# A change to a kernel

A Trainium2 kernel in raw Bass. Each change is traced through the code before it is run; then its result is given, and at the end why.

## The inputs

From the reference program:

~~~python
kernel_name = 'mk_seq_postln_d1_jaxref_r4_970e31'
~~~

The reference program's inputs, by name, type and shape:

~~~text
L0_attn_x: float32 [4, 1024, 256]
L0_attn_Wq: float32 [256, 16, 64]
L0_attn_bq: float32 [16, 64]
L0_attn_Wk: float32 [256, 16, 64]
L0_attn_bk: float32 [16, 64]
L0_attn_Wv: float32 [256, 16, 64]
L0_attn_bv: float32 [16, 64]
L0_attn_Wo: float32 [16, 64, 256]
L0_attn_bo: float32 [256]
L0_ffn_w_ln1: float32 [256]
L0_ffn_w_ln2: float32 [256]
L0_ffn_W_kvd: float32 [256, 64]
L0_ffn_W_qd: float32 [256, 64]
L0_ffn_W_ku: float32 [64, 128]
L0_ffn_W_qu: float32 [64, 128]
L0_ffn_W_vu: float32 [64, 256]
L0_ffn_W_ropeq: float32 [64, 128]
L0_ffn_W_ropek: float32 [256, 128]
L0_ffn_W_o: float32 [256, 256]
L0_ffn_Wg_s: float32 [256, 256]
L0_ffn_Wu_s: float32 [256, 256]
L0_ffn_Wd_s: float32 [256, 256]
L0_ffn_Wg_r: float32 [7, 256, 256]
L0_ffn_Wu_r: float32 [7, 256, 256]
L0_ffn_Wd_r: float32 [7, 256, 256]
L0_ffn_W_router: float32 [256, 7]
L0_ffn_routing_bias: float32 [7]
~~~

## The kernel

This version passes the check below. Parts that the changes do not touch are left out, as marked.

~~~python
from collections import namedtuple
from contextlib import ExitStack
import concourse.bass as bass
import concourse.mybir as mybir
import numpy as np
ALU = mybir.AluOpType
ACT = mybir.ActivationFunctionType
AX = mybir.AxisListType
F32 = mybir.dt.float32
BF16 = mybir.dt.bfloat16
F32R = mybir.dt.float32r
P = 128
U32, I32 = mybir.dt.uint32, mybir.dt.int32
B, S, D = 4, 1024, 256
DC = D // P
ST = S // P
HALF = 512
NH = S // HALF
HEADS, HD = 16, 64
PAIRS = HEADS * HD // P
LN_EPS = 1e-5
Z_EPS = 1e-6
DMA = 16
def linear_attention(nc, x, Wq, bq, Wk, bk, Wv, bv, Wo, bo, x1):
# ... lines 25 to 40 left out
    with ExitStack() as ctx:
# ... lines 42 to 45 left out
        def sem(name):
            return ctx.enter_context(nc.semaphore(name))
# ... lines 48 to 50 left out
        ident = sb("ident1", [P, P])
# ... lines 52 to 91 left out
        const_ready, pick_step = sem("const_ready"), sem("pick_step")
# ... lines 93 to 110 left out
        def _(sp):
# ... lines 112 to 117 left out
            for dst, v, landed in ((bq_c, bq, q_in), (bv_c, bv, o_in)):
                sp.dma_start(dst[:], v.rearrange("(a b) m -> (b m) a", b=2),
                             allow_slow_non_contiguous=True).then_inc(landed, DMA)
# ... lines 121 to 136 left out
        def _(pool):
            pool.memset(ident[:], 0.0).then_inc(const_ready, 1)
# ... lines 139 to 153 left out
            for part in range(2):
                for i in range(2):
                    cols = pick[:, :, :, HD * i:HD * i + HD]
                    pool.wait_ge(pick_step, 6 + 2 * part + i)
# ... lines 158 to 160 left out
            def batch(b, last):
                pool.wait_ge(r_in, b * DMA + DMA)
                pool.tensor_tensor(res[:], res[:], bo_b[:].unsqueeze(1).broadcast_to([P, ST, D]),
                                   ALU.add).then_inc(r_ready, 1)
                pool.wait_ge(mv_ready, b * ST + ST)
                pool.tensor_tensor(ve[:], mv[:, :, 1], eps[:], ALU.add).then_inc(rs_step, 1)
# ... lines 167 to 172 left out
        def _(act):
            act.sem_inc(q_free, 2)
            def k_exp(b):
                for n in range(KN):
                    act.wait_ge(a_used, b * AN + (TK + n + 1))
                    nc.scalar.activation(ke[:, n % 4, :], ku[:, n % 4, :], ACT.Exp, bias=neg1[:]).then_inc(e_ready, 1)
                    if isinstance(b, int) and b == 0 and n == KN // 2:
                        act.wait_ge(q_in, 2 * DMA)
                        nc.scalar.copy(wq_hi[:], wq).then_inc(w_hi_ready, 1)
            act.wait_ge(k_in, 2 * DMA)
            nc.scalar.copy(wk_hi[:], wk).then_inc(w_hi_ready, 1)
# ... lines 184 to 187 left out
            def batch(b, last):
# ... lines 189 to 195 left out
                for s in range(STEPS):
# ... lines 197 to 201 left out
                    if 0 <= s - 2 < PAIRS:
# ... lines 203 to 205 left out
                        nc.scalar.copy(kvT[HD:P, p % 2, HD:P], psV[HD:P, HD:P]).then_inc(kvt_ready, 1)
                act.wait_ge(x_used, b * XN + (XP + X_OF[("kx", PAIRS - 1)] + 1))
                flat = ksb[:].rearrange("p a h -> p (a h)")
                for i in range(2):
                    rows = slice(HD * i, HD * i + HD)
                    for first in (i, HEADS + i):
                        nc.scalar.copy(flat[rows, first:first + 34 * (PAIRS - 1) + 1:34], kx[rows, :, D]).then_inc(ksb_ready, 1)
# ... lines 213 to 218 left out
        def _(dve):
            dve.sem_inc(qe_free, 4)
            def turned_x(b):
                for n in range(TK):
                    dve.wait_ge(a_ready, b * AN + (n + 1))
                    cols, src = slice(n * 256, (n + 1) * 256), psA[n % 2][:].rearrange("p (c t) -> p c t", c=DC)
                    dve.tensor_copy(xT_hi[:, :, cols], src).then_inc(xh_ready, 1)
                    dve.wait_ge(xh_ready, b * TK + (n + 1))
                    dve.tensor_tensor(xT_lo[:, :, cols], src, xT_hi[:, :, cols], ALU.subtract).then_inc(a_used, 1)
            turned_x(0)
            dve.wait_ge(k_in, 2 * DMA)
            dve.tensor_scalar(bk1[:], bk1[:], 1.0, None, ALU.add).then_inc(bias_ready, 1)
            dve.wait_ge(w_hi_ready, 1)
            dve.tensor_tensor(wk_lo[:], wk, wk_hi[:], ALU.subtract).then_inc(w_lo_ready, 1)
            dve.wait_ge(bias_ready, 1)
            def other_weights():
                dve.wait_ge(w_hi_ready, 2)
                dve.tensor_tensor(wq_lo[:], wq, wq_hi[:], ALU.subtract).then_inc(w_lo_ready, 1)
                dve.tensor_scalar(bq1_c[:], bq_c[:], 1.0, None, ALU.add).then_inc(bias_ready, 1)
                dve.wait_ge(o_in, 4 * DMA)
                dve.wait_ge(const_ready, 9)
                for i in range(2):
                    rows = slice(HD * i, HD * i + HD)
                    dve.tensor_copy(bvr[rows, :, HD * i:HD * i + HD],
                                    bv_c[rows, :].unsqueeze(2).broadcast_to([HD, PAIRS, HD])).then_inc(bias_ready, 1)
            def scale_q(b, n):
                half, p = n // PAIRS, n % PAIRS
                cols = qf[:, p, half * HALF:(half + 1) * HALF]
                dve.wait_ge(zb_ready, b * KN + (n + 1))
                dve.tensor_tensor(cols, cols, psQ[n % 2][:], ALU.mult).then_inc(scaled, 1)
            def k_features(b, z_of=None):
# ... lines 250 to 256 left out
                for n in range(KN):
# ... lines 258 to 260 left out
                    cols = slice((n % NH) * HALF, (n % NH + 1) * HALF)
                    dve.tensor_tensor(ku[:, n % 4, :], psA[(TK + n) % 2][:], bk1[:, cols], ALU.add).then_inc(a_used, 1)
# ... lines 263 to 273 left out
            def batch(b, last):
                for n in range(KN):
                    p, half = n // NH, n % NH
# ... lines 277 to 279 left out
                for i, (what, p) in enumerate(ring_x[:2 * PAIRS]):
# ... lines 281 to 283 left out
                    else:
                        dve.scalar_tensor_tensor(mm[:, p, :], bvwo[:, p, :], kx[:, p, D:XW], psX[i % 2][:, 0:D],
                                                 ALU.mult, ALU.add).then_inc(x_used, 1)
# ... lines 287 to 290 left out
                dve.tensor_scalar(den[:], psV[:, 0:HALF // 2], Z_EPS, None, ALU.add).then_inc(z_step, 1)
# ... lines 292 to 296 left out
                dve.scalar_tensor_tensor(zc[:], z_hi[:].bitcast(F32), lo_rows[:], z[:], ALU.mult, ALU.add).then_inc(zc_ready, 1)
# ... lines 298 to 306 left out
                for t in range(ST + 2):
                    if t < ST:
                        i = X_OF[("out", t)]
                        dve.wait_ge(x_ready, b * XN + (XP + i + 1))
                        dve.tensor_tensor(h[:, t, :], psX[i % 2][:, 0:D], res[:, t, :], ALU.add).then_inc(x_used, 1)
# ... lines 312 to 330 left out
        def _(pe):
# ... lines 332 to 348 left out
            def spread_z(b, n):
                half, p = n // PAIRS, n % PAIRS
# ... lines 351 to 358 left out
            def k_product(b, z_of=None):
                for n in range(KN):
                    s, half = n // NH, n % NH
                    pe.wait_ge(a_used, b * AN + max(TK + n - 1, TK if n == 0 else 0))
                    tok, cols = slice(s * P, (s + 1) * P), slice(half * HALF, (half + 1) * HALF)
                    product(psA[(TK + n) % 2][:], lambda c: xT_hi[:, c, tok], lambda c: xT_lo[:, c, tok],
                            lambda c: wk_hi[:, c, cols], lambda c: wk_lo[:, c, cols]).then_inc(a_ready, 1)
# ... lines 366 to 376 left out
            def batch(b, last_batch):
                for n in range(KN):
                    p, half = n // NH, n % NH
# ... lines 380 to 448 left out
QK_ROWS = 96
RMS_EPS = 1e-5
VW = 32
Latent = namedtuple("Latent", "sync gpsimd scalar vector tensor act_rel dve_rel l_ready")
Softmax = namedtuple("Softmax", "sync gpsimd scalar vector tensor load_first prepare")
def latent_projections(nc, x1, w_ln1, W_kvd, W_qd, W_ku, W_qu, W_vu, W_ropeq, W_ropek, rope, qp, kp, v_dram, ctx, ring_ctx, spare):
# ... lines 455 to 460 left out
    def sem(name):
        return ctx.enter_context(nc.semaphore("lp_" + name))
    ident = sb("ident2", [P, P])
# ... lines 464 to 470 left out
    cos, sin = sb("cos", [P, S]), sb("sin", [P, S])
    xin, xn = sb("xin", [P, ST, D]), sb("xn", [P, ST, D])
    ssq, rms, rn = sb("ssq", [P, ST]), sb("rms", [P, ST]), sb("rn", [P, ST])
    inv_d, half, eps = sb("inv_d", [P, ST]), sb("half", [P, ST]), sb("eps2", [P, ST])
    xT = sb("xnT", [P, DC, S])
    lat = sb("lat", [P, S])
    rot = sb("rot", [P, 2, S])
    r1 = spare[:, 0:2].rearrange("p a h t -> p (a h t)").rearrange("p (j s) -> p j s", s=S)
    t1, t2 = (spare[:, 2, 2 * i:2 * i + 2].rearrange("p h t -> p (h t)") for i in range(2))
    part = sb("part", [P, 4, 3, S], BF16)
    vs = sb("vs", [P, NG, ST, GH, VW])
    ring = [ring_ctx.enter_context(nc.psum_tensor(f"lp_ps{i}", [P, S], F32)) for i in range(4)]
# ... lines 483 to 485 left out
    const_ready, w_ready = sem("const2_ready"), sem("w2_ready")
# ... lines 487 to 490 left out
    def sync(sp, early):
# ... lines 492 to 496 left out
        for i, (rows, w) in enumerate(((slice(0, LAT), W_ku), (slice(LAT, P), W_qu), (slice(LAT, P), W_ropeq))):
# ... lines 498 to 500 left out
        for i, table in enumerate((cos, sin)):
            sp.dma_start(table[:], rope[i].unsqueeze(1).broadcast_to([ROPE_W, MH, S])).then_inc(w_in, DMA)
# ... lines 503 to 509 left out
        def batch(b, last):
            def store(j):
                dst = (kp, kp, qp, qp)[j]
                rows = slice(P * (j % 2), P * (j % 2) + P)
                sp.wait_ge(l_ready, b * 4 + (j + 1))
                for i in range(3):
                    sp.dma_start(dst[b, i, rows, :], part[:, j, i, :]).then_inc(part_out[j], DMA)
# ... lines 517 to 522 left out
            store(Q)
            store(QR)
        load_x(1)
        with sp.Fori(0, B - 2) as b:
            batch(b, False)
# ... lines 528 to 536 stand in the diff
    def gpsimd(pool, early):
        pool.memset(w_v[:], 0.0).then_inc(const_ready, 1)
        pool.memset(w_up[:], 0.0).then_inc(const_ready, 1)
        pool.memset(ident[:], 0.0).then_inc(const_ready, 1)
        pool.memset(inv_d[:], 1.0 / D).then_inc(const_ready, 1)
        pool.memset(half[:], 0.5).then_inc(const_ready, 1)
# ... lines 543 to 546 left out
        pool.affine_select(out=ident[:], in_=ident[:], compare_op=ALU.not_equal, fill=1.0, base=0,
                           pattern=[[-1, P]], channel_multiplier=1).then_inc(const_ready, 1)
        def norm(b):
# ... lines 550 to 552 left out
            pool.tensor_tensor(rms[:], rms[:], half[:], ALU.pow).then_inc(rms_step, 1)
            pool.wait_ge(rms_step, b * 3 + 2)
            pool.tensor_tensor(rms[:], rms[:], eps[:], ALU.add).then_inc(rms_step, 1)
        def batch(b, last):
            for j in range(4):
# ... lines 558 to 560 left out
                pool.tensor_tensor(part[:, j, 2, :], r1[:, j, :], part[:, j, 1, :], ALU.subtract).then_inc(l_ready, 1)
        norm(0)
        early(pool)
# ... lines 564 to 566 left out
    def scalar(act):
# ... lines 568 to 571 left out
        def transposed(b):
            for i in range(2):
                act.wait_ge(pe_done, b * PEN + (i + 1))
                nc.scalar.copy(xT[:, :, i * HALF:(i + 1) * HALF],
# ... lines 576 to 579 left out
        def high(b, j, src):
            act.wait_ge(part_out[j], b * PARTS + 1)
            nc.scalar.copy(part[:, j, 0, :], src).then_inc(h_ready, 1)
        def batch(b, last):
            act.wait_ge(pe_done, b * PEN + (PE0 + LATENT + 1))
            nc.scalar.copy(lat[:], ring[3][:]).then_inc(act_rel, 1)
# ... lines 586 to 593 left out
            for i in range(2):
                act.wait_ge(pe_done, b * PEN + (PE0 + VAL0 + i + 1))
                nc.scalar.copy(vs[:, :, 4 * i:4 * i + 4, :, 0:MHD],
# ... lines 597 to 606 left out
    def vector(dve):
# ... lines 608 to 618 left out
        for i, rows in enumerate((slice(0, LAT), slice(LAT, P), slice(LAT, P))):
# ... lines 620 to 622 left out
        def normalise(b):
# ... lines 624 to 626 left out
            if not (isinstance(b, int) and b == 0):
# ... lines 628 to 631 left out
        def rotate(b, i, use):
            src = ring[use % 3]
            dve.wait_ge(pe_done, b * PEN + (PE0 + use + 1))
            dve.tensor_tensor(t1, src[:], cos[:], ALU.mult).then_inc(rope_step, 1)
            dve.tensor_tensor(t2[0:64, :], src[64:P, :], sin[0:64, :], ALU.mult)
            dve.tensor_tensor(t2[64:P, :], src[0:64, :], sin[64:P, :], ALU.mult).then_inc(dve_rel, 1)
            dve.wait_ge(rope_step, b * 2 + (i + 1))
            dve.wait_ge(dve_rel, b * 4 + (2 if i == 0 else 5))
            dve.tensor_tensor(rot[:, i, :], t1, t2, ALU.add).then_inc(rot_ready, 1)
        def split(b, j, src, rel):
            dve.wait_ge(h_ready, b * 4 + (j + 1))
            dve.wait_ge(part_out[j], b * PARTS + 1)
            dve.tensor_tensor(r1[:, j, :], src, part[:, j, 0, :], ALU.subtract).then_inc(rel, 1)
        def middle(b, j):
            dve.tensor_copy(part[:, j, 1, :], r1[:, j, :]).then_inc(m_ready, 1)
# ... lines 647 to 666 left out
    def tensor(pe):
        pe.wait_ge(const_ready, 9)
        def transposes(b, first):
            pe.wait_ge(xn_ready, b * ST + ST)
            for i in range(2):
                if not first:
# ... lines 673 to 676 left out
                for c in range(DC):
                    for s in range(4):
                        at = c * HALF + s * P
                        last = pe.transpose(ring[(TR0 + i) % 3][:, at:at + P], xn[:, 4 * i + s, c * P:(c + 1) * P], ident[:])
# ... lines 681 to 683 left out
        def project(use, pairs):
            for h in range(NH):
                cols = slice(h * HALF, (h + 1) * HALF)
                for i, (w, src) in enumerate(pairs):
                    last = pe.matmul(ring[3 if use == LATENT else use % 3][:, cols], w, src[:, cols], start=i == 0, stop=i == len(pairs) - 1)
# ... lines 689 to 715 left out
def rope_table():
    inv = (1.0 / np.float32(10000.0) ** (np.arange(0, ROPE_W, 2, dtype=np.float32) / np.float32(ROPE_W))).astype(np.float32)
    angle = np.arange(S, dtype=np.float32)[None, :] * np.concatenate([inv, inv])[:, None]
    sign = np.where(np.arange(ROPE_W) < ROPE_W // 2, -1, 1).astype(np.float32)[:, None]
    return np.stack([np.cos(angle), np.sin(angle) * sign]).astype(np.float32)
GH = 4
NG = MH // GH
HI, MID, LO = range(3)
ROWS = QK_ROWS + 3
NEG = -3.0e38
Y_UNITS = [(i, jj, part) for i in range(ST) for part in range(i // 4 + 1) for jj in range(GH // 2)]
Y_STEPS = [(0, i) for i in range(4)] + [(1, i) for i in range(ST)]
def softmax_attention(nc, qp, kp, v_dram, y_dram, slots, ctx, pt, latent):
# ... lines 729 to 734 stand in the diff
        return ctx.enter_context(nc.sbuf_tensor("sm_" + name, shape, dt))
    def sem(name):
        return ctx.enter_context(nc.semaphore("sm_" + name))
    def bank(name, n=None):
        return ctx.enter_context(nc.psum_tensor("sm_" + name, [P, HALF] if n is None else [P, n, HALF], F32))
    qs = [sb(f"qs{i}", [ROWS, GH, S], BF16) for i in range(NG)]
    ks = [sb(f"ks{i}", [ROWS, GH, S], BF16) for i in range(NG)]
    vp = [sb(f"vp{i}", [P, ST, GH * VW]) for i in range(NG)]
    ident = sb("ident3", [P, P], BF16)
    mask = sb("mask", [P, P], BF16)
    mask_t = sb("mask_t", [P, P], BF16)
    zero = sb("zero", [P, GH * ST])
    clear = sb("clear", [P, D])
    ones = sb("ones", [ROWS - QK_ROWS, S], BF16)
    mx = [sb(f"mx{i}", [P, 2, ST, GH]) for i in range(2)]
    neg = [sb(f"neg{i}", [P, GH * ST]) for i in range(2)]
    rem = [sb(f"rem{i}", [P, GH * ST]) for i in range(2)]
    nb = [sb(f"nb{i}", [P, 3, GH * ST], BF16) for i in range(2)]
    mt = [sb(f"mt{i}", [QK_ROWS, P], BF16) for i in range(2)]
    yb = [sb(f"yb{i}", [P, HALF]) for i in range(2)]
    psB = [bank("psS0"), bank("psS1")]
    psA = [bank("psMax0", 2)]
    psB += [bank("psS2")]
    psO = bank("psO")
# ... lines 759 to 765 stand in the diff
    max_ready, max_used = sem("max_ready"), sem("max_used")
    mx_ready, neg_step = sem("mx_ready"), sem("neg_step")
    mt_ready, mt_copied = sem("mt_ready"), sem("mt_copied")
# ... lines 769 to 780 stand in the diff
            f = src[b, part].rearrange("(d h) t -> d h t", h=MH)[:, GH * g:GH * g + GH, :]
            if n == 1:
                return f.rearrange("d h t -> d (h t)")
            if same:
                return f.rearrange("d h t -> d (h t)").unsqueeze(0).broadcast_to([n, MHD, GH * S])
            return src[b, part:part + n].rearrange("c (d h) t -> c d h t", h=MH)[:, :, GH * g:GH * g + GH, :]\
                .rearrange("c d h t -> c d (h t)")
        for dst, src, same in ((qs[g], qp, True), (ks[g], kp, False)):
            for lo, n, part in ((0, 3, HI), (48, 2, MID if same else HI), (80, 1, LO if same else HI)):
                sp.dma_start(dst[lo:lo + 16 * n].rearrange("p h t -> p (h t)"),
                             rows(src, part, n, same)).then_inc(load_in[g], DMA)
        sp.dma_start(vp[g][:], v_dram[b, :, g * ST * GH * VW:(g + 1) * ST * GH * VW].rearrange("t (i c) -> t i c", i=ST)).then_inc(load_in[g], DMA)
    def sync(sp):
# ... lines 794 to 800 stand in the diff
                             src[part * 32:(part + 1) * 32, :]).then_inc(m_in, DMA)
        def store_y(b, g, qh):
            sp.wait_ge(y_copied, at(b, g, 2, qh + 1))
            sp.sem_inc(y_turn, 1)
            sp.dma_start(y_dram[b, qh, g], yb[qh][:]).then_inc(y_out[qh], DMA)
        def group(b, g, last):
            if not (last and g == NG - 1):
                sp.wait_ge(pv_done, at(b, g, SN, 3))
            if not (last and g > 0):
                load(sp, b, g + 3)
# ... lines 811 to 818 left out
        for rows in slots:
            n_rows = rows.shape[0] // P
            sp.dma_start(rows.rearrange("(n p) d -> p n d", p=P),
                         clear[:].unsqueeze(1).broadcast_to([P, n_rows, D])).then_inc(cleared, DMA)
# ... lines 823 to 827 left out
    def prepare(pool):
        pool.memset(clear[:], 0.0).then_inc(clear_ready, 1)
        pool.memset(zero[:], 0.0).then_inc(const_ready, 1)
        pool.memset(ident[:], 0.0).then_inc(const_ready, 1)
        pool.memset(mask[:], 0.0).then_inc(const_ready, 1)
        pool.memset(mask_t[:], 0.0).then_inc(const_ready, 1)
        pool.wait_ge(const_ready, 4)
        pool.affine_select(out=ident[:], in_=ident[:], compare_op=ALU.not_equal, fill=1.0, base=0,
                           pattern=[[-1, P]], channel_multiplier=1).then_inc(const_ready, 1)
        pool.affine_select(out=mask[:], in_=mask[:], compare_op=ALU.is_ge, fill=NEG, base=0,
                           pattern=[[-1, P]], channel_multiplier=1).then_inc(const_ready, 1)
# ... lines 839 to 860 stand in the diff
        for b in range(B - 1):
            for g in range(NG):
                group(b, g, False)
        for g in range(NG):
            group(B - 1, g, True)
    def vector(dve):
        dve.sem_inc(max_used, 2)
        def unit(b, g, u):
            g, par = g, g % 2
            i, jj, part = Y_UNITS[u]
            if u == 0 and not (isinstance(b, int) and b == 0 and g < 2):
                dve.wait_ge(neg_step, at(b, g - 2, 5, 1))
            w = P * (i + 1) - HALF * part if part == i // 4 else HALF
            dve.wait_ge(max_ready, at(b, g, UN, u + 1))
            dve.tensor_reduce(mx[par][:, part, i, 2 * jj:2 * jj + 2], psA[u % 2][:, :, 0:w],
                              AX.X, ALU.max).then_inc(max_used, 1)
            if u == UN - 1:
                dve.wait_ge(max_used, at(b, g, UN, UN + 2))
                dve.tensor_tensor(mx[par][:, 0, 4:ST], mx[par][:, 0, 4:ST], mx[par][:, 1, 4:ST],
                                  ALU.max).then_inc(mx_ready, 1)
# ... lines 881 to 884 left out
        def group(b, g, last):
            for k in range(SN):
                ahead, us = (1, (12 + 2 * k, 13 + 2 * k)) if k < 6 else (2, (2 * k - 12, 2 * k - 11))
                if not (last and g + ahead >= NG):
                    for u in us:
                        unit(b, g + ahead, u)
        for b in range(B - 1):
            for g in range(NG):
                group(b, g, False)
        for g in range(NG):
            group(B - 1, g, True)
    def scalar(act):
        act.wait_ge(latent.l_ready, 4 * B)
# ... lines 898 to 914 stand in the diff
                n = HALF * (qh + 1) - q0
                if k == 9 and not (last and g == NG - 1):
                    copy_maxima(b, g)
                for j in range(GH):
                    act.wait_ge(s_ready, at(b, g, EN, k * GH + j + 1))
                    if j == 0:
                        act.wait_ge(pv_done, at(b, g, SN, k + 1))
                    nc.scalar.activation(pt[:, k % 3, j, 0:n], psB[(k * GH + j) % 3][:, 0:n], ACT.Exp).then_inc(e_ready, 1)
                    if j == 0 and k == 1 and not (first and g == 0):
# ... lines 924 to 928 left out
        for b in range(1, B - 1):
            for g in range(NG):
                group(b, g, False, False)
        for g in range(NG):
            group(B - 1, g, False, True)
# ... lines 934 to 940 stand in the diff
            if u == 0:
                over = g // NG
                pe.wait_ge(load_in[g % NG], (b + over) * LOAD + LOAD)
            diagonal = part == i // 4
            w = P * (i + 1) - HALF * part if diagonal else HALF
# ... lines 946 to 952 stand in the diff
                                 kk[0:QK_ROWS, j, part * HALF:part * HALF + w], start=True, stop=not diagonal)
                if diagonal:
                    last = pe.matmul(psA[u % 2][:, a, w - P:w], ident[:], mask[:], start=False, stop=True)
            last.then_inc(max_ready, 1)
# ... lines 957 to 964 stand in the diff
                pe.wait_ge(max_used, at(b, NG - 1, UN, UN + 1))
            else:
                pe.wait_ge(max_used, at(b, g + 2, UN, 7))
# ... lines 968 to 973 stand in the diff
                transpose_maxima(0, -1)
            unit(0, 1, u)
        pe.wait_ge(ones_ready, NG * DMA)
        pe.wait_ge(latent.dve_rel, 4 * B + 1)
        def weighted_sum(b, g, k):
# ... lines 979 to 981 left out
            pe.wait_ge(e_ready, at(b, g, EN, (k + 1) * GH + 3))
            if i == 0 and not (isinstance(b, int) and b == 0 and g == 0 and qh == 0):
                pe.wait_ge(y_copied, at(b, g, 2, qh))
            for j in range(GH):
                last = pe.matmul(psO[VW * j:VW * (j + 1), q0 - HALF * qh:HALF], vp[g % NG][:, i, VW * j:VW * (j + 1)],
                                 pt[:, k % 3, j, 0:n], start=i == 0, stop=i == 4 * qh + 3)
            last.then_inc(pv_done, 1)
        def group(b, g, first, last):
# ... lines 990 to 997 stand in the diff
                for j in range(GH):
                    pe.wait_ge(e_ready, at(b, g, EN, k * GH + j + 1))
                    diagonal = i // 4 == qh
                    done = pe.matmul(psB[(k * GH + j) % 3][:, 0:n], ks[g][:, j, i * P:(i + 1) * P], qs[g][:, j, q0:q0 + n],
                                     start=True, stop=not diagonal)
                    if diagonal:
                        done = pe.matmul(psB[(k * GH + j) % 3][:, 0:P], ident[:], mask_t[:], start=False, stop=True)
# ... lines 1005 to 1011 stand in the diff
                if k >= 1:
                    weighted_sum(b, g, k - 1)
                elif not (first and g == 0):
                    weighted_sum(b if g > 0 else b - 1, g - 1 if g > 0 else NG - 1, SN - 1)
# ... lines 1016 to 1023 left out
    return Softmax(sync, gpsimd, scalar, vector, tensor, load_first, prepare)
def latent_and_softmax(nc, x1, w_ln1, W_kvd, W_qd, W_ku, W_qu, W_vu, W_ropeq, W_ropek, rope, qp, kp, v_dram, y_dram, slots):
    with ExitStack() as ctx:
        pt = ctx.enter_context(nc.sbuf_tensor("pt", [P, 3, GH, HALF], F32))
# ... lines 1028 to 1033 left out
        def _(sp):
            latent.sync(sp, softmax.load_first)
# ... lines 1036 to 1053 left out
TT = HALF // P
NCOL = NBLK * TT
# ... lines 1056 to 1060 left out
GROUP_TILES = tuple(TOPK * (hi - lo) + ER - 1 for lo, hi in GROUP_COLS)
GROUP_FIRST = (0, GROUP_TILES[0])
NG2 = len(GROUP_COLS)
NTILE = sum(GROUP_TILES)
# ... lines 1065 to 1068 left out
def routing(nc, ctx, logit, xn_all, sw, idx, tile_e, slots_dram):
    def sb(name, shape, dt=F32):
        return ctx.enter_context(nc.sbuf_tensor("ro_" + name, shape, dt))
    def sem(name):
        return ctx.enter_context(nc.semaphore("ro_" + name))
# ... lines 1074 to 1084 left out
    tri, ones = sb("tri", [P, P], BF16), sb("ones", [P, P], BF16)
    const_ready, p_ready, chain, map_ready, rank_ready, idx_ready = (sem(n) for n in (
        "const_ready", "prob_ready", "step", "map_ready", "rank_ready", "idx_ready"))
# ... lines 1088 to 1094 left out
    def cols(g):
        lo, hi = GROUP_COLS[g]
        return slice(lo, hi), hi - lo
    def wide(v, n):
        return v[:, 0:n].unsqueeze(2).broadcast_to([P, n, ER])
    def constants(pool):
# ... lines 1101 to 1103 left out
        pool.memset(ones[:], 1.0).then_inc(const_ready, 1)
# ... lines 1105 to 1110 left out
    def shares(act, g):
        s, n = cols(g)
# ... lines 1113 to 1122 left out
    def top_first(dve, g):
        s, n = cols(g)
# ... lines 1125 to 1128 left out
        then(dve, dve.scalar_tensor_tensor(prob[:, 0:n, :], hot1[:, 0:n, :], -2.0, prob[:, 0:n, :], ALU.mult, ALU.add))
    def top_second(dve, g):
        s, n = cols(g)
        best(dve, n, top2, hot2)
    def counts(dve, g):
        s, n = cols(g)
        then(dve, dve.tensor_tensor(both[:, 0:n, :], hot1[:, 0:n, :], hot2[:, 0:n, :], ALU.add))
        then(dve, dve.tensor_reduce(n_tiles[:], both[:, 0:n, :].rearrange("p s e -> p e s"), AX.X, ALU.add))
# ... lines 1137 to 1174 left out
        n, at = GROUP_TILES[g], GROUP_FIRST[g]
# ... lines 1176 to 1188 left out
def output_and_router(nc, y_dram, x1, W_o, w_ln2, W_router, routing_bias,
                      Wg_s, Wu_s, Wd_s, Wg_r, Wu_r, Wd_r, wgu_hi, wgu_lo, wd, xn_all, acc, logit, route):
    with ExitStack() as ctx:
# ... lines 1192 to 1195 left out
        def sem(name):
            return ctx.enter_context(nc.semaphore("rt_" + name))
        ident = sb("ident4", [P, P])
# ... lines 1199 to 1203 left out
        half, inv_d, eps = sb("half4", [P, TT]), sb("inv_d4", [P, TT]), sb("eps4", [P, TT])
# ... lines 1205 to 1215 left out
        const_ready = sem("const4_ready")
# ... lines 1217 to 1258 left out
        def _(pool):
            pool.memset(ident[:], 0.0).then_inc(const_ready, 1)
            pool.memset(half[:], 0.5).then_inc(const_ready, 1)
# ... lines 1262 to 1267 left out
            def split(e):
# ... lines 1269 to 1274 left out
                pool.tensor_tensor(wgu_lo[:, e].rearrange("p c j n -> p j c n"), w_raw[:, i, 0:2],
                                   wgu_hi[:, e].rearrange("p c j n -> p j c n"), ALU.subtract).then_inc(w_lo_ready, 1)
                pool.tensor_tensor(wd[:, e, :, 1, :], w_raw[:, i, 2], wd[:, e, :, 0, :], ALU.subtract).then_inc(w_lo_ready, 1)
            pool.wait_ge(w_in, 4 * DMA)
            for t in range(NBLK):
# ... lines 1280 to 1282 left out
                pool.tensor_tensor(rms[:], rms[:], half[:], ALU.pow).then_inc(rms_step, 1)
                pool.wait_ge(rms_step, t * 3 + 2)
                pool.tensor_tensor(rms[:], rms[:], eps[:], ALU.add).then_inc(rms_step, 1)
                split(t)
        @block.scalar
        def _(act):
            def first(t, seen):
                for i in range(2):
                    act.wait_ge(t_ready, seen + (i + 1))
                    nc.scalar.copy(ynT[:, :, i * 256:(i + 1) * 256], psT[i][:].rearrange("p (c n) -> p c n", c=DC)).then_inc(t_used, 1)
# ... lines 1293 to 1296 left out
            def second(t, seen):
                if t >= 1:
                    act.wait_ge(l_ready, t)
                for i in range(2):
                    act.wait_ge(t_ready, seen + (i + 1))
                    nc.scalar.copy(xnT[:, :, i * 256:(i + 1) * 256], psT[i][:].rearrange("p (c n) -> p c n", c=DC)).then_inc(t_used, 1)
            def high(e):
                i = e % 2
                act.wait_ge(raw_in[i], (e // 2 + 1) * 3 * DMA)
                nc.scalar.copy(wd[:, e, :, 0, :], w_raw[:, i, 2]).then_inc(w_hi_ready, 1)
                act.wait_ge(raw_scaled, DC * (e + 1))
                nc.scalar.copy(wgu_hi[:, e].rearrange("p c j n -> p j c n"), w_raw[:, i, 0:2]).then_inc(w_hi_ready, 1)
# ... lines 1309 to 1319 left out
        def _(dve):
# ... lines 1321 to 1324 left out
            def first(t):
                for s in range(TT):
                    src = psY[s % 2][:].rearrange("p (h m) -> p h m", m=VW)
                    dve.wait_ge(y_ready, t * TT + (s + 1))
                    dve.reciprocal(rden[:, s, :], src[:, :, MHD]).then_inc(den_ready, 1)
                    dve.wait_ge(den_ready, t * TT + (s + 1))
                    dve.tensor_tensor(yn[:, s, :].rearrange("p (h m) -> p h m", m=MHD), src[:, :, 0:MHD],
                                      rden[:, s, :].unsqueeze(2).broadcast_to([P, MH, MHD]), ALU.mult).then_inc(y_used, 1)
            def second(t):
                dve.wait_ge(x1_in[t % 2], (t // 2 + 1) * DMA)
                for s in range(TT):
                    dve.wait_ge(o_ready, t * 2 + (s // 2 + 1))
                    dve.tensor_tensor(x2s[:, s, :], psW[s // 2][:, (s % 2) * D:(s % 2 + 1) * D], acc[:, t * TT + s, :],
                                      ALU.add).then_inc(x2_ready, 1)
            def sum_x(t):
                dve.wait_ge(x2_ready, t * TT + TT)
                dve.tensor_tensor(acc[:, t * TT:(t + 1) * TT, :], x2s[:], acc[:, t * TT:(t + 1) * TT, :], ALU.add).then_inc(sum_ready, 1)
# ... lines 1342 to 1347 left out
            def logits(t):
                dve.wait_ge(l_ready, t + 1)
                dve.tensor_tensor(logit[:, t * TT:(t + 1) * TT, :], psL[:, 0:8 * TT].rearrange("p (s e) -> p s e", e=8)[:, :, 0:ER],
                                  rb[:].unsqueeze(1).broadcast_to([P, TT, ER]), ALU.add).then_inc(l_used, 1)
# ... lines 1352 to 1428 left out
XRING, YRING, GRING = 4, 3, 16
STORE_LAG = 4
def experts(nc, slots, y_slots, wgu_hi, wgu_lo, wd, xn_all, acc, sw, idx, tile_e, route, out):
# ... lines 1432 to 1438 left out
    with ExitStack() as ctx:
# ... lines 1440 to 1443 left out
        def sem(name):
            return ctx.enter_context(nc.semaphore("ex_" + name))
        ident = sb("ident", [P, P])
# ... lines 1447 to 1455 left out
        ve, rstd, nm, nb = (sb(n, [P, NCOL]) for n in ("ve", "rstd", "neg_mean", "bias"))
        zero = sb("zero", [P, TT])
# ... lines 1458 to 1465 left out
        const_ready = sem("const_ready")
# ... lines 1467 to 1481 left out
        def _(sp):
            def load(j):
                g = group_of(j)
                if j == GROUP_FIRST[g]:
                    lo, hi = GROUP_COLS[g]
                    sp.wait_ge(scattered[g], TOPK * (hi - lo) * DMA)
                if j >= XRING:
                    sp.wait_ge(x_turned, EARLY + j - XRING + 1)
                sp.dma_start(xg[:, j % XRING, :], slots[g][(j - GROUP_FIRST[g]) * P:(j - GROUP_FIRST[g] + 1) * P, :]).then_inc(x_in[j % XRING], DMA)
# ... lines 1491 to 1506 left out
        def _(pool):
            pool.memset(ident[:], 0.0).then_inc(const_ready, 1)
            pool.memset(eps[:], LN_EPS).then_inc(const_ready, 1)
            pool.memset(mhalf[:], -0.5).then_inc(const_ready, 1)
            pool.memset(zero[:], 0.0).then_inc(const_ready, 1)
# ... lines 1512 to 1516 left out
            def gather(t):
                g = max(g for g in range(NG2) if t * TT >= GROUP_COLS[g][0])
                if t * TT == GROUP_COLS[g][0]:
                    done = GROUP_FIRST[g] + GROUP_TILES[g]
                    for i in range(YRING):
                        pool.wait_ge(y_out[i], len(range(i, done, YRING)) * DMA)
# ... lines 1523 to 1529 left out
            def rsqrt(t):
                pool.wait_ge(mv_ready, t * TT + TT)
                cols = slice(t * TT, (t + 1) * TT)
                pool.tensor_tensor(ve[:, cols], mv[:, cols, 1], eps[:], ALU.add).then_inc(rs_step, 1)
                pool.wait_ge(rs_step, t + 1)
                pool.tensor_tensor(rstd[:, cols], ve[:, cols], mhalf[:], ALU.pow).then_inc(rs_step2, 1)
                pool.tensor_tensor(nm[:, cols], zero[:], mv[:, cols, 0], ALU.subtract).then_inc(rs_step2, 1)
                pool.wait_ge(rs_step2, 2 * t + 2)
                pool.tensor_tensor(nb[:, cols], nm[:, cols], rstd[:, cols], ALU.mult).then_inc(rs_ready, 1)
# ... lines 1539 to 1544 left out
        def _(act):
# ... lines 1546 to 1551 left out
            def x_high(n):
# ... lines 1553 to 1555 left out
                nc.scalar.copy(xT_hi[:, n % 2].rearrange("p c t -> p (c t)"), psX[n % 2][:, 0:D]).then_inc(x_hi_ready, 1)
# ... lines 1557 to 1561 left out
            def h_high(n):
# ... lines 1563 to 1565 left out
                nc.scalar.copy(hT_hi[:, n % 2].rearrange("p c t -> p (c t)"), psH[n % 2][:, 0:D]).then_inc(h_hi_ready, 1)
            def down_low(n):
# ... lines 1568 to 1570 left out
                nc.scalar.copy(dl[:, n % 2, :], psD[:, D:HALF]).then_inc(dl_ready, 1)
# ... lines 1572 to 1588 left out
        def _(dve):
            def x_low(n):
# ... lines 1591 to 1593 left out
                dve.tensor_tensor(xT_lo[:, n % 2].rearrange("p c t -> p (c t)"), psX[n % 2][:, 0:D],
                                  xT_hi[:, n % 2].rearrange("p c t -> p (c t)"), ALU.subtract).then_inc(x_lo_ready, 1)
# ... lines 1596 to 1600 left out
            def h_low(n):
# ... lines 1602 to 1604 left out
                dve.tensor_tensor(hT_lo[:, n % 2].rearrange("p c t -> p (c t)"), psH[n % 2][:, 0:D],
                                  hT_hi[:, n % 2].rearrange("p c t -> p (c t)"), ALU.subtract).then_inc(h_lo_ready, 1)
            def shared_low(n, s):
                dve.wait_ge(d_ready, n + 1)
                dve.tensor_tensor(acc[:, s, :], psD[:, D:HALF], acc[:, s, :], ALU.add).then_inc(acc_half, 1)
# ... lines 1610 to 1675 left out
        def _(pe):
            pe.wait_ge(const_ready, 5)
            picked = {}
            def turn_x(n):
                if n >= 2:
                    pe.wait_ge(x_lo_ready, n - 1)
                if col_of(n) is not None:
                    src = xn_all[:, col_of(n), :]
                else:
                    j = n - EARLY
                    pe.wait_ge(x_in[j % XRING], (j // XRING + 1) * DMA)
                    src = xg[:, j % XRING, :]
# ... lines 1688 to 1785 left out
~~~

## The check

Each version is built for the chip and then run in the instruction-level simulator with its race detector on. The run must end, and the outputs must be finite and agree with the reference within bounds. A version can fail by a data race, a semaphore race, a deadlock, NaN or inf, wrong values, a read of memory that it has not written, or a refusal by the build. The simulator fills memory that was never written with NaN and refuses most reads of bytes that still belong to an earlier tile. The race detector takes semaphore waits and drains, with what follows from them, as order. Queue order serves between TensorE's matmuls and transposes, except in the row-tile case below; on another engine it does not order a compute instruction's write after an earlier compute instruction's read, whatever the distance. It also counts as data races, when nothing orders them, two engines on one PSUM bank and 32-partition quadrant, reads included; two matmuls from different row tiles of one tiling mode into one bank and quadrant; and two Pool instructions in which different Q7 cores both read or both write the same 16 partitions, the cores being counted from each operand's start partition. A wait on an engine's compute instruction covers its earlier compute instructions. Most reads of SBUF or PSUM bytes last written under another tensor's name are refused, padding included.

## Change 1, to the kernel above

~~~diff
--- before.py
+++ after.py
@@ -528,9 +528,11 @@
         for j in range(4):
             sp.wait_ge(part_out[j], PARTS + 1)
         sp.wait_ge(v_out, DMA + 1)
+        early(sp, 0)
         batch(B - 2, True)
-        early(sp)
+        early(sp, 1)
         batch(B - 1, True)
+        early(sp, 2)
         for j in range(4):
             sp.wait_ge(part_out[j], B * PARTS + 1)
         sp.wait_ge(v_out, B * DMA + 1)
@@ -729,6 +731,8 @@
     UN, SN = len(Y_UNITS), len(Y_STEPS)
     EN = SN * GH
     LOAD = 7 * DMA
+    FIRST_UNITS = sum(1 for i, jj, part in Y_UNITS if i < ST // 2)
+    MCOLS = GH * ST // 2
     def at(b, g, per, n):
         return b * (NG * per) + (g * per + n)
     def sb(name, shape, dt=F32):
@@ -759,7 +763,7 @@
     psA += [bank("psMax1", 2)]
     psM = psA[0]
     load_in = [sem(f"load_in{i}") for i in range(NG)]
-    m_in = sem("m_in")
+    m_in, half_step = sem("m_in"), sem("half_step")
     clear_ready, cleared = sem("clear_ready"), sem("cleared")
     y_out = [sem(f"y_out{i}") for i in range(2)]
     const_ready, ones_ready = sem("const3_ready"), sem("ones_ready")
@@ -769,12 +773,12 @@
     s_ready, e_ready = sem("s_ready"), sem("exp_ready")
     y_turn = sem("y_turn")
     pv_done, y_copied = sem("pv_done"), sem("y_copied")
-    def load_first(sp):
-        sp.wait_ge(const_ready, 8)
-        for i in range(NG):
-            sp.dma_start(ks[i][QK_ROWS:ROWS], ones[:].unsqueeze(1).broadcast_to([ROWS - QK_ROWS, GH, S])).then_inc(ones_ready, DMA)
-        for g in range(3):
-            load(sp, 0, g)
+    def load_first(sp, g):
+        load(sp, 0, g)
+        if g == 1:
+            sp.wait_ge(const_ready, 10)
+            for i in range(NG):
+                sp.dma_start(ks[i][QK_ROWS:ROWS], ones[:].unsqueeze(1).broadcast_to([ROWS - QK_ROWS, GH, S])).then_inc(ones_ready, DMA)
     def load(sp, b, g):
         b, g = (b, g) if g < NG else (b + 1, g - NG)
         def rows(src, part, n, same):
@@ -794,7 +798,7 @@
         for i in range(2):
             sp.sem_inc(y_out[i], 1)
         def store_maxima(b, g):
-            sp.wait_ge(mt_copied, at(b, g, 1, 2))
+            sp.wait_ge(mt_copied, at(b, g, 1, 3))
             dst, src = qs[(g + 1) % NG], mt[(g + 1) % 2]
             for part in range(3):
                 sp.dma_start(dst[QK_ROWS + part:QK_ROWS + part + 1].rearrange("p h (i t) -> p (h i) t", t=P),
@@ -839,22 +843,33 @@
         pool.affine_select(out=mask_t[:], in_=mask_t[:], compare_op=ALU.is_ge, fill=NEG, base=0,
                            pattern=[[1, P]], channel_multiplier=-1).then_inc(const_ready, 1)
         pool.memset(ones[:], 1.0).then_inc(const_ready, 1)
+        for i in range(2):
+            pool.memset(nb[i][:], 0.0).then_inc(const_ready, 1)
     def gpsimd(pool):
         def negate(b, g, par):
             def done(n):
                 return at(b, g, 5, n)
             pool.wait_ge(mx_ready, at(b, g, 1, 1))
-            pool.tensor_tensor(neg[par][:].rearrange("p (j i) -> p j i", j=GH), zero[:].rearrange("p (j i) -> p j i", j=GH),
-                               mx[par][:, 0].rearrange("p i j -> p j i"), ALU.subtract).then_inc(neg_step, 1)
-            pool.wait_ge(neg_step, done(1))
-            pool.tensor_tensor(nb[par][:, HI], neg[par][:], zero[:], ALU.add).then_inc(neg_step, 1)
-            pool.wait_ge(neg_step, done(2))
-            pool.tensor_tensor(rem[par][:], neg[par][:], nb[par][:, HI], ALU.subtract).then_inc(neg_step, 1)
-            pool.wait_ge(neg_step, done(3))
-            pool.tensor_tensor(nb[par][:, MID], rem[par][:], zero[:], ALU.add).then_inc(neg_step, 1)
-            pool.wait_ge(neg_step, done(4))
-            pool.tensor_tensor(nb[par][:, LO], rem[par][:], nb[par][:, MID], ALU.subtract).then_inc(neg_step, 1)
-        negate(0, 0, 0)
+            out = [nb[par][:, c].rearrange("p (j i) -> p j i", j=GH) for c in range(3)]
+            parts(par, slice(0, GH * ST), slice(0, ST), out, neg_step, done)
+        def parts(par, cols, tiles, out, step, done):
+            def by_head(t):
+                return t[:, cols].rearrange("p (j i) -> p j i", j=GH)
+            minus, rest, none = by_head(neg[par]), by_head(rem[par]), by_head(zero)
+            pool.tensor_tensor(minus, none, mx[par][:, 0, tiles].rearrange("p i j -> p j i"), ALU.subtract).then_inc(step, 1)
+            pool.wait_ge(step, done(1))
+            pool.tensor_tensor(out[HI], minus, none, ALU.add).then_inc(step, 1)
+            pool.wait_ge(step, done(2))
+            pool.tensor_tensor(rest, minus, out[HI], ALU.subtract).then_inc(step, 1)
+            pool.wait_ge(step, done(3))
+            pool.tensor_tensor(out[MID], rest, none, ALU.add).then_inc(step, 1)
+            pool.wait_ge(step, done(4))
+            pool.tensor_tensor(out[LO], rest, out[MID], ALU.subtract).then_inc(step, 1)
+        first_parts = nb[0][:].rearrange("p c n -> p (c n)").rearrange("p (x j c i) -> p x c j i", x=2, j=GH, c=3)
+        pool.wait_ge(max_used, FIRST_UNITS + 2)
+        parts(0, slice(0, MCOLS), slice(0, ST // 2), [first_parts[:, 0, c] for c in range(3)], half_step, lambda n: n)
+        pool.wait_ge(mx_ready, 1)
+        parts(0, slice(MCOLS, GH * ST), slice(ST // 2, ST), [first_parts[:, 1, c] for c in range(3)], neg_step, lambda n: n)
         def group(b, g, last):
             if not (last and g == NG - 1):
                 negate(b, g + 1, (g + 1) % 2)
@@ -898,17 +913,24 @@
         act.sem_inc(e_ready, 3)
         def copy_maxima(b, g):
             par = (g + 1) % 2
-            act.wait_ge(mt_ready, at(b, g, 1, 2))
+            act.wait_ge(mt_ready, at(b, g, 1, 3))
             nc.scalar.copy(mt[par][:], psM[0:QK_ROWS, 0, 0:P]).then_inc(mt_copied, 1)
         def copy_y(b, g, qh):
             act.wait_ge(pv_done, at(b, g, SN, (SN if qh else 4) + 3))
             act.wait_ge(y_out[qh], at(b, g, DMA, 1))
             nc.scalar.copy(yb[qh][:], psO[:]).then_inc(y_copied, 1)
+        def send_first(half, src):
+            tiles = slice(half * HALF, half * HALF + HALF)
+            for j in range(GH):
+                at = (half * GH + j) * 12
+                act.dma_start(qs[0][QK_ROWS:ROWS, j, tiles], src[at:at + 12, :]).then_inc(m_in, DMA)
+        act.wait_ge(mt_ready, 1)
+        nc.scalar.copy(mt[1][:], psM[0:QK_ROWS, 0, 0:P]).then_inc(mt_copied, 1)
+        act.wait_ge(mt_copied, 1)
+        send_first(0, mt[1])
         copy_maxima(0, -1)
-        act.wait_ge(mt_copied, 1)
-        for part in range(3):
-            act.dma_start(qs[0][QK_ROWS + part:QK_ROWS + part + 1].rearrange("p h (i t) -> p (h i) t", t=P),
-                          mt[0][part * 32:(part + 1) * 32, :]).then_inc(m_in, DMA)
+        act.wait_ge(mt_copied, 2)
+        send_first(1, mt[0])
         def group(b, g, first, last):
             for k, (qh, i) in enumerate(Y_STEPS):
                 q0 = max(HALF * qh, P * i)
@@ -934,7 +956,7 @@
         copy_y(B - 1, NG - 1, 1)
     def tensor(pe):
         pe.sem_inc(pv_done, 3)
-        pe.wait_ge(const_ready, 7)
+        pe.wait_ge(const_ready, 10)
         pe.wait_ge(latent.act_rel, 5 * B)
         def unit(b, g, u):
             i, jj, part = Y_UNITS[u]
@@ -946,7 +968,9 @@
             q, kk = qs[g % NG], ks[g % NG]
             pe.wait_ge(max_used, at(b, g, UN, u + 1))
             if u == (4 if b == 0 and g == 1 else 6) and not (b == 0 and g == 0):
-                pe.wait_ge(mt_copied, at(b, g - 2, 1, 2))
+                pe.wait_ge(mt_copied, at(b, g - 2, 1, 3))
+            if u == FIRST_UNITS + 4 and b == 0 and g == 0:
+                pe.wait_ge(mt_copied, 1)
             for a in range(2):
                 j = 2 * jj + a
                 last = pe.matmul(psA[u % 2][:, a, 0:w], q[0:QK_ROWS, j, i * P:(i + 1) * P],
@@ -957,8 +981,7 @@
         def transpose_maxima(b, g, last=False):
             par = (g + 1) % 2
             pe.wait_ge(neg_step, at(b, g, 5, 10))
-            if not (isinstance(b, int) and b == 0 and g == -1):
-                pe.wait_ge(mt_copied, at(b, g, 1, 1))
+            pe.wait_ge(mt_copied, at(b, g, 1, 2))
             if g < 0:
                 pe.wait_ge(max_used, at(b, 1, UN, 5))
             elif last and g + 2 >= NG:
@@ -968,6 +991,11 @@
             pe.matmul(psM[0:QK_ROWS, 0, 0:P], nb[par][:].rearrange("p c n -> p (c n)"), ident[:],
                       start=True, stop=True).then_inc(mt_ready, 1)
         for u in range(UN):
+            if u == FIRST_UNITS + 4:
+                pe.wait_ge(half_step, 5)
+                pe.wait_ge(max_used, FIRST_UNITS + 5)
+                pe.matmul(psM[0:QK_ROWS, 0, 0:P], nb[0][:].rearrange("p c n -> p (c n)"), ident[:],
+                          start=True, stop=True).then_inc(mt_ready, 1)
             unit(0, 0, u)
         for u in range(8):
             if u == 4:
@@ -990,8 +1018,10 @@
             for k, (qh, i) in enumerate(Y_STEPS):
                 q0 = max(HALF * qh, P * i)
                 n = HALF * (qh + 1) - q0
-                if k == 0:
-                    pe.wait_ge(m_in, at(b, g, 3 * DMA, 3 * DMA))
+                if first and g == 0 and k == 0:
+                    pe.wait_ge(m_in, GH * DMA)
+                if k == (4 if first and g == 0 else 0):
+                    pe.wait_ge(m_in, at(b, g, 3 * DMA, 2 * GH * DMA))
                 ahead, us = (1, (12 + 2 * k, 13 + 2 * k)) if k < 6 else (2, (2 * k - 12, 2 * k - 11))
                 if first and g == 0 and k < 4:
                     us = range(8 + 3 * k, 11 + 3 * k)
@@ -1005,7 +1035,7 @@
                     done.then_inc(s_ready, 1)
                     if len(us) == 3 and j >= 1:
                         unit(b, g + ahead, us[j - 1])
-                    elif len(us) == 2 and j % 2 == 1 and not (last and g + ahead >= NG):
+                    elif len(us) == 2 and j % 2 == 0 and not (last and g + ahead >= NG):
                         unit(b, g + ahead, us[j // 2])
                 if k == 9 - 1 and not (last and g == NG - 1):
                     transpose_maxima(b, g, last)
~~~

### Trace

1. Hunks in order.
   - Latent `sync`: `early(sp)` becomes `early(sp, 0)`, `(sp, 1)`, `(sp, 2)` around the last two batches.
   - Constants: `FIRST_UNITS` and `MCOLS`. New semaphore `half_step`.
   - `load_first(sp, g)` loads one group; the `ones` rows go out at g == 1 after `const_ready` 10.
   - `store_maxima` waits `mt_copied` one higher.
   - `prepare` zeroes `nb[0]` and `nb[1]`; Pool splits the first negation into two halves with a new column order in `nb[0]`.
   - ACT: an extra copy psM to `mt[1]`, then eight DMAs on `m_in` into `qs[0][96:99]`.
   - PE: `const_ready` 10, shifted `mt_copied` waits, an extra transpose before unit 12, `m_in` waits split in two, and units issued at even j.

2. Constants. `Y_UNITS` gives 2 units for each i of 0..3 (8) and 4 for each i of 4..7 (16), so UN = 24, `FIRST_UNITS` = 8 and `MCOLS` = 16. `const_ready` had zero, ident, mask, mask_t, three selects and ones, which is 8; two `nb` memsets make 10. PE and sync both wait for 10, so the counts agree.

3. Do the early loads read DRAM before it is written? `load(sp, 0, g)` reads batch 0 of `qp`, `kp` and `v_dram`. The lines `sp.wait_ge(part_out[j], PARTS + 1)` and `sp.wait_ge(v_out, DMA + 1)` still stand before `early(sp, 0)`. Groups 0, 1 and 2 are each loaded once. The destinations are separate `sm_` tensors. `prepare` does not depend on sync, so the wait for 10 ends.

4. Pool, first half. `max_used` starts at 2, so the wait for 10 covers units 0..7, exactly i = 0..3 of `mx[0][:, 0]`. Columns 0:16 of neg, rem and zero view as [P,4,4]. `half_step` runs 1..5, each step waited for before its result is read. The `nb` memset is ordered through `const_ready` 10, PE, `max_ready` and `max_used`.

5. Pool, second half. `mx_ready` 1 follows unit 23 and its merge. `neg_step` runs 1..5, and `transpose_maxima(0,-1)` waits for -5 + 10 = 5. DVE's reuse of `mx[0]` waits for `neg_step` 1, which covers both first reads.

6. Can the second half write `nb[0]` while PE's extra transpose reads all 96 columns? The transpose is issued before unit 12. `mx_ready` needs `max_ready` 24, and a PE instruction's increment covers the earlier ones. The Pool write therefore comes later. Columns 48..95 hold zeros at the transpose, so no NaN enters it.

7. psM is `psA[0]`. Before unit 12, `max_used` 13 means units 0..10 have been read, the last even one included. Unit 12 then waits for `mt_copied` 1 before overwriting the bank. For the second transpose, `max_used` 24 + 5 = 29 means group 1 unit 2 is read, and the transpose itself waits for `mt_copied` 1. Unit 4 of group 1 waits for at(0,-1,1,3) = 2. No bank is shared at that point.

8. Counters later on. Group 0's regular transpose produces `mt_ready` 3 and `mt_copied` 3; `copy_maxima(0,0)` waits for 3, `store_maxima(0,0)` for 3, and group 2 unit 6 for at(0,0,1,3) = 3. They match by one uniform shift.

9. Layout. `nb[0]` is viewed as (x j c i) with strides 48, 12, 4, 1. DMA j of half x takes rows (4x + j)*12 .. +12, ordered c then i, into 3 partitions by 512 elements. The element count is 1536 on both sides and the order agrees. The `load` function already pairs differently shaped sides of equal size.

10. Even-j units. At k = 8 units 4 and 5 go out at j = 0 and 2, before the transpose. At k = 9 unit 6 waits for `mt_copied`, but ACT does `copy_maxima` before the exps of k = 9. No cycle appears in the printed lines.

11. Does `copy_maxima(0,0)` overwrite `mt[1]` while the first four DMAs still read it? Its `mt_ready` 3 comes from PE at k = 8, after `m_in` 128 at k = 4. All eight DMAs have landed by then.

12. `m_in` totals. Eight first DMAs give 128; group g needs b*192 + g*48 + 128. Group 1 needs 176 = 128 + 48. Full waits are sound.

13. Now the partial wait, `pe.wait_ge(m_in, GH * DMA)` = 64 at group 0, k = 0. Is it met only by `send_first(0, mt[1])`? ACT issues four DMAs on `m_in`, waits for `mt_ready` 2 and `mt_copied` 2, then issues `send_first(1, mt[0])`, four more on the same semaphore. Nothing between them waits for `m_in`.

14. Could PE's order keep the second four back until 64 has been seen? The opposite holds. PE issues `transpose_maxima(0, -1)` at u == 4 of the group 1 loop, and unit 4 there waits for `mt_copied` 2, both before `group(0, 0, ...)` reaches the wait. All eight DMAs can therefore be in flight at the wait.

15. What the wait proves. The Trainium skill's DMA page, "Why a DMA increments its semaphore by 16 and not by 1", says two DMAs in flight sharing one semaphore can fill each other's count. It also says completion is not first-in-first-out per issuing engine. The value 64 may hold second-half increments while part of the first half is missing. The QK matmul reads `qs[g][:, j, q0:q0 + n]` including rows 96..98, columns 0..511, which the first-half DMAs write. The later `m_in` 128 at k = 4 comes after those reads.

16. Both symptoms share this cause: the wait can be met by different increments, and the `qs[0]` reads are unordered behind the DMAs. The wait itself is the defect and is reached before the reads. It does not depend on values, since simulated timing may well have landed the first half long before.

17. Weighing. Bank hand-over, `nb` and `mt` reuse, layout and counters close on printed lines. The remaining fault is the 64-of-128 wait on `m_in`. A semaphore race is forecast ahead of the data race on `qs[0]`; a pass remains possible only if the detector credits one queue's DMAs with order.

Verdict before the run: it fails with a semaphore race (chance of passing: 20 in 100).

### Result

The version failed with a semaphore race.

~~~text
SemaphoreRace: PE (I-6580) waits for semaphore $166 sm_m_in >= 64, which can be met by Activation (I-3462) (incremented it to 16), Activation (I-3463) (incremented it to 32), Activation (I-3464) (incremented it to 48), Activation (I-3465) (incremented it to 64) and also by Activation (I-3469) (incremented it to 80), Activation (I-3470) (incremented it to 96), Activation (I-3471) (incremented it to 112), Activation (I-3472) (incremented it to 128): on hardware the wait may pass after either.
~~~

## Trying a fix

Step 15 found it: PE I-6580 waits for `m_in` 64, while Activation I-3462 to I-3465 (first half) and I-3469 to I-3472 (second half) share that count. The first half needs its own semaphore; `m_in` then starts at 64, so its later waits drop by 64.

~~~diff
--- before.py
+++ after.py
@@ -764,5 +764,5 @@
     psM = psA[0]
     load_in = [sem(f"load_in{i}") for i in range(NG)]
-    m_in, half_step = sem("m_in"), sem("half_step")
+    m_in, half_in, half_step = sem("m_in"), sem("half_in"), sem("half_step")
     clear_ready, cleared = sem("clear_ready"), sem("cleared")
     y_out = [sem(f"y_out{i}") for i in range(2)]
@@ -924,5 +924,5 @@
             for j in range(GH):
                 at = (half * GH + j) * 12
-                act.dma_start(qs[0][QK_ROWS:ROWS, j, tiles], src[at:at + 12, :]).then_inc(m_in, DMA)
+                act.dma_start(qs[0][QK_ROWS:ROWS, j, tiles], src[at:at + 12, :]).then_inc(m_in if half else half_in, DMA)
         act.wait_ge(mt_ready, 1)
         nc.scalar.copy(mt[1][:], psM[0:QK_ROWS, 0, 0:P]).then_inc(mt_copied, 1)
@@ -1020,7 +1020,7 @@
                 n = HALF * (qh + 1) - q0
                 if first and g == 0 and k == 0:
-                    pe.wait_ge(m_in, GH * DMA)
+                    pe.wait_ge(half_in, GH * DMA)
                 if k == (4 if first and g == 0 else 0):
-                    pe.wait_ge(m_in, at(b, g, 3 * DMA, 2 * GH * DMA))
+                    pe.wait_ge(m_in, at(b, g, 3 * DMA, GH * DMA))
                 ahead, us = (1, (12 + 2 * k, 13 + 2 * k)) if k < 6 else (2, (2 * k - 12, 2 * k - 11))
                 if first and g == 0 and k < 4:
~~~

`half_in` reaches 64 only when all four first-half DMAs have landed. `m_in` reaches 64 with the second half; group 1 then needs 112 = 64 + 48, and `store_maxima(0, 0)` adds its 48 only after the wait at k = 4. The `qs[0]` halves are disjoint columns. One more semaphore is needed, and the failing number 166 suggests room. A later fault hidden by the first stop is the remaining risk. Chance of passing: 86 in 100.

The patched version stopped with an error in the simulator.

~~~text
RuntimeError: Attempt to update semaphore #138 ex_ln_ready but uncleared and last updated by r_ready
~~~

### A second try, on top of the first

The run no longer reports the race on `m_in`, but the first patch fell short: its extra semaphore disturbed a later stage. The message says number 138, allocated as `ex_ln_ready` in `experts`, still carries a count last updated under `r_ready` of `linear_attention`. Stages take semaphores from one supply and reuse numbers. Change 1 added `half_step` and the patch added `half_in`, two beyond the passing kernel; the shift likely moved `ex_ln_ready` onto a number that left-out code never clears. Whether `half_step` alone already did so is not shown. This repair adds none. `const_ready` stands at 10 before the first-half steps, so they can count 11 to 15. The four first-half DMAs can join the four of `ones_ready`, whose only printed wait stands directly before group 0 and becomes the full 128.

~~~diff
--- before.py
+++ after.py
@@ -764,5 +764,5 @@
     psM = psA[0]
     load_in = [sem(f"load_in{i}") for i in range(NG)]
-    m_in, half_in, half_step = sem("m_in"), sem("half_in"), sem("half_step")
+    m_in = sem("m_in")
     clear_ready, cleared = sem("clear_ready"), sem("cleared")
     y_out = [sem(f"y_out{i}") for i in range(2)]
@@ -868,5 +868,5 @@
         first_parts = nb[0][:].rearrange("p c n -> p (c n)").rearrange("p (x j c i) -> p x c j i", x=2, j=GH, c=3)
         pool.wait_ge(max_used, FIRST_UNITS + 2)
-        parts(0, slice(0, MCOLS), slice(0, ST // 2), [first_parts[:, 0, c] for c in range(3)], half_step, lambda n: n)
+        parts(0, slice(0, MCOLS), slice(0, ST // 2), [first_parts[:, 0, c] for c in range(3)], const_ready, lambda n: 10 + n)
         pool.wait_ge(mx_ready, 1)
         parts(0, slice(MCOLS, GH * ST), slice(ST // 2, ST), [first_parts[:, 1, c] for c in range(3)], neg_step, lambda n: n)
@@ -924,5 +924,5 @@
             for j in range(GH):
                 at = (half * GH + j) * 12
-                act.dma_start(qs[0][QK_ROWS:ROWS, j, tiles], src[at:at + 12, :]).then_inc(m_in if half else half_in, DMA)
+                act.dma_start(qs[0][QK_ROWS:ROWS, j, tiles], src[at:at + 12, :]).then_inc(m_in if half else ones_ready, DMA)
         act.wait_ge(mt_ready, 1)
         nc.scalar.copy(mt[1][:], psM[0:QK_ROWS, 0, 0:P]).then_inc(mt_copied, 1)
@@ -993,5 +993,5 @@
         for u in range(UN):
             if u == FIRST_UNITS + 4:
-                pe.wait_ge(half_step, 5)
+                pe.wait_ge(const_ready, 15)
                 pe.wait_ge(max_used, FIRST_UNITS + 5)
                 pe.matmul(psM[0:QK_ROWS, 0, 0:P], nb[0][:].rearrange("p c n -> p (c n)"), ident[:],
@@ -1002,5 +1002,5 @@
                 transpose_maxima(0, -1)
             unit(0, 1, u)
-        pe.wait_ge(ones_ready, NG * DMA)
+        pe.wait_ge(ones_ready, (NG + GH) * DMA)
         pe.wait_ge(latent.dve_rel, 4 * B + 1)
         def weighted_sum(b, g, k):
@@ -1019,6 +1019,4 @@
                 q0 = max(HALF * qh, P * i)
                 n = HALF * (qh + 1) - q0
-                if first and g == 0 and k == 0:
-                    pe.wait_ge(half_in, GH * DMA)
                 if k == (4 if first and g == 0 else 0):
                     pe.wait_ge(m_in, at(b, g, 3 * DMA, GH * DMA))
~~~

The semaphore count returns to that of the passing kernel, so later numbers should fall as they did there. Waits for `const_ready` 10 stay sound: Pool adds 11 only after `max_used` 10, which follows PE's wait and hence all ten counted increments. `ones_ready` 128 needs all eight DMAs and precedes every read of rows 96 to 98. A left-out wait on either semaphore is the chief risk. Chance of passing: 87 in 100.

The patched version passed the check.

The run confirms the split counts and fits the account of shifted semaphore numbers, which guessed at left-out clearing code. Forecast 1 asked only whether there was room below 256; the second error concerned reuse. The patch cures the race: `ones_ready` is awaited in full directly before group 0, and the second half is still awaited only at `k` = 4. The patched version was not run on a chip.

## Why change 1 failed

A wait proves that a DMA has landed only if no increment outside its own set can fill its count. An increment that a wait for DMAs does not count is harmless only when it is ordered after the wait or after the counted increments, and the second half was ordered after neither. Before the change, all three first DMAs were awaited together: `3 * DMA`, the full 48.

The second error follows another rule: a semaphore taken from a shared supply must be clear when a later stage first updates it. Before the change the allocation met that rule; the patched version adds no semaphore to it.

A chip would be harmed (not run). The Trainium skill's DMA page states that increments of DMAs in flight on one semaphore fill each other's count. Its HWDGE rule also posts 16 − k at once. With outer dims 3 and 12 as written, k = 3, so five issued DMAs post 65 without waiting for any data. The score matmul could then read rows 96 to 98 of `qs[0]` before they arrive.

The trace in hindsight. Steps 13 to 15 decided it. Recounted: `const_ready` 8 + 2 = 10, and 15 in the patched version with the five first-half steps; `max_used` 10 covers units 0 to 7; 13 covers units 0 to 10; 29 reaches group 1 unit 2; `m_in` for group 1 was 128 + 48 = 176 and is 64 + 48 = 112 in the patched version. The result settles the doubt in step 17: the detector did not credit one queue's DMAs with the order that this wait needed. The trace did not ask what a new semaphore does to the stages after it; the second run raised that question. The patched version keeps the split negation, the extra transpose, the bank hand-over and the even-j units, and its pass bears out those closures under the check.

To carry over. When a change splits one batch of DMAs so that a consumer starts after the first part, check that no wait asks for a partial count of a semaphore that is also incremented by DMAs ordered neither after that wait nor after the increments it counts. Before adding a semaphore for this, check what a later stage expects of the numbers it reuses.
